# A change to a kernel

A Trainium2 kernel in raw Bass for eight cores. Each change is traced through the code before it is run; then its result is given, and at the end why.

## The inputs

From the reference program:

~~~python
kernel_name = 'mk_recurrent_d1_jaxref_4096_6a0637'
def setup_inputs(seed: int = 0):
    np.random.seed(seed)
    _w = jnp.asarray
    def _L0_attn_setup():
        import math
        import jax, jax.numpy as jnp
        import numpy as np
        B, T, E = (2, 2048, 4096)
        H, HKV = (32, 8)
        DH = E // H
        G = H // HKV
        ROPE_THETA = 500000.0
        ROPE_FACTOR = 32.0
        HI_FREQ_FACTOR = 4.0
        LO_FREQ_FACTOR = 1.0
        ORIG_CTX = 8192
        def _rope_cos_sin(t_len):
            inv_freq = 1.0 / ROPE_THETA ** (jnp.arange(0, DH, 2, dtype=jnp.float32) / DH)
            wavelen = 2.0 * math.pi / inv_freq
            cut_lo = ORIG_CTX / HI_FREQ_FACTOR
            cut_hi = ORIG_CTX / LO_FREQ_FACTOR
            inv_freq = jnp.where(wavelen > cut_hi, inv_freq / ROPE_FACTOR, inv_freq)
            smooth = (ORIG_CTX / wavelen - LO_FREQ_FACTOR) / (HI_FREQ_FACTOR - LO_FREQ_FACTOR)
            smoothed = (1.0 - smooth) * inv_freq / ROPE_FACTOR + smooth * inv_freq
            is_medium = ~(wavelen < cut_hi) & ~(wavelen > cut_lo)
            inv_freq = jnp.where(is_medium, smoothed, inv_freq)
            pos = jnp.arange(t_len, dtype=jnp.float32)
            freqs = pos[:, None] * inv_freq[None, :]
            emb = jnp.concatenate([freqs, freqs], axis=-1)
            return (jnp.cos(emb), jnp.sin(emb))
        def _rotate_half(x):
            x1, x2 = jnp.split(x, 2, axis=-1)
            return jnp.concatenate([-x2, x1], axis=-1)
        key = jax.random.key(seed)
        kx, kq, kk, kv, ko = jax.random.split(key, 5)
        w = lambda k, shape: jax.random.normal(k, shape, jnp.float32) * 0.02
        return {'x': jax.random.normal(kx, (B, T, E), jnp.float32), 'Wq': w(kq, (E, E)), 'Wk': w(kk, (HKV * DH, E)), 'Wv': w(kv, (HKV * DH, E)), 'Wo': w(ko, (E, E))}
    _L0_attn_in = _L0_attn_setup()
    def _L0_ffn_setup():
        import jax, jax.numpy as jnp
        import numpy as np
        ALPHA = 32
        R = 16
        SCALING = ALPHA / R
        key = jax.random.key(seed)
        k1, k2, k3, k4 = jax.random.split(key, 4)
        B_, S, D = (4, 2048, 4096)
        H, r, O = (8, R, 4096)
        x = jax.random.normal(k1, (B_, S, D), dtype=jnp.float32)
        A = jax.random.normal(k2, (H, r, D), dtype=jnp.float32) * 0.02
        Bm = jax.random.normal(k3, (H, O, r), dtype=jnp.float32) * 0.02
        Wr = jax.random.normal(k4, (H, D), dtype=jnp.float32) * 0.02
        br = jnp.zeros((H,), dtype=jnp.float32)
        return {'x': x, 'A': A, 'B': Bm, 'Wr': Wr, 'br': br}
    _L0_ffn_in = _L0_ffn_setup()
    _d = {
        "L0_attn_x": _L0_attn_in["x"],
        "L0_attn_Wq": _L0_attn_in["Wq"],
        "L0_attn_Wk": _L0_attn_in["Wk"],
        "L0_attn_Wv": _L0_attn_in["Wv"],
        "L0_attn_Wo": _L0_attn_in["Wo"],
        "L0_ffn_A": _L0_ffn_in["A"],
        "L0_ffn_B": _L0_ffn_in["B"],
        "L0_ffn_Wr": _L0_ffn_in["Wr"],
        "L0_ffn_br": _L0_ffn_in["br"],
    }
    _x0 = _d["L0_attn_x"]
    _d["L0_attn_x"] = jax.random.normal(jax.random.fold_in(jax.random.key(seed), 1), (8, 2048, 4096), dtype=_x0.dtype)
    del _x0
    return _d
~~~

## The kernel

This version passes the check below. Parts that the changes do not touch are left out, as marked.

~~~python
import math
import numpy as np
from contextlib import ExitStack
import concourse.bass as bass
import concourse.mybir as mybir
from concourse.bass_utils import run_bass_kernel_spmd
F32 = mybir.dt.float32
BF16 = mybir.dt.bfloat16
AF = mybir.ActivationFunctionType
ALU = mybir.AluOpType
AX = mybir.AxisListType
ISQ = 1.0 / math.sqrt(128.0)
LN_EPS = 1e-5
MASKED = -1.0e30
T, E, HKV, GQ = 2048, 4096, 8, 4
NH = HKV * GQ
NEC, TBL, TCH = E // 128, T // 128, T // 512
NSTEP = 16 * NH
LAG = 3
XS = 7
RING = 12
NPR = 7
GROUP_SLICES = (
    [[("Q", 4 * h + 1), ("K", h + 1), ("Q", 4 * h + 2), ("V", h + 1), ("Q", 4 * h + 3), ("Q", 4 * h + 4)]
     for h in range(HKV - 1)]
    + [[("Q", 29), ("Q", 30), ("Q", 31)]]
)
FIRST = 3
SLICES = [("K", 0), ("V", 0), ("A", 0)] + [s for g in GROUP_SLICES for s in g]
NSL = len(SLICES)
LAST_ROW = 50
def piece_table():
    out, base = [], FIRST * 128
    for g, slices in enumerate(GROUP_SLICES):
        chunks = 4 * len(slices)
        halves = 2 * (LAST_ROW if g == HKV - 1 else 64)
        w = [0.0]
        for i in range(halves):
            w.append(w[-1] + 1.0)
        ends = []
        for k in range(1, chunks):
            at = min(range(3, halves - 4, 4), key=lambda i: abs(w[i] / w[-1] - k / chunks))
            ends.append(max(at, ends[-1] + 4 if ends else 3))
        limit = halves - 4 - (halves - 4 - 3) % 4
        for k in range(chunks - 2, -1, -1):
            ends[k] = min(ends[k], limit)
            limit = ends[k] - 4
        ends.append(halves)
        lo = 0
        for k, hi in enumerate(ends):
            for i in range(lo, hi):
                a = round(32 * (w[i] - w[lo]) / (w[hi] - w[lo]))
                b = round(32 * (w[i + 1] - w[lo]) / (w[hi] - w[lo]))
                out.append((base + 32 * k + a, base + 32 * k + b))
            lo = hi
        for i in range(halves, 128):
            out.append((base + 32 * chunks, base + 32 * chunks))
        base += 32 * chunks
    return out
PIECES = piece_table()
ENDS = [[] for _ in range(NSTEP + LAG + 4)]
MIDDLE = {}
USED = {}
for _hs, (_a, _b) in enumerate(PIECES):
    for _m in range(_a, _b):
        if _m % 32 == 31:
            ENDS[_hs // 2].append(_m // 32)
            MIDDLE[_m // 32] = _hs % 2 == 0
        if _m % 128 >= 96 and _m % 4 == 3:
            USED[8 * (_m // 128) + (_m % 32) // 4] = _hs // 2
IN_EIGHTHS = 12
BEFORE = 28
LOADS = [[] for _ in range(NSTEP + LAG + 4)]
for _e in range(BEFORE, 8 * NSL):
    LOADS[max(USED.get(_e - RING, 0), 0)].append(_e)
def unit(s, b):
    hg, r = divmod(s, 16)
    return 24 * hg + (r if r < 8 else 8 + 2 * (r - 8)) + b
def units(s):
    return 1 if s % 16 < 8 else 2
def unit_cols(s, b):
    n = (s % 16 + 1) * 128
    return min(n - 1024 * b, 1024)
NU = 24 * NH
def pv_of(step):
    s0 = step - LAG
    if s0 < 0 or s0 >= NSTEP or s0 % 2 == 0:
        return None
    return s0 // 2
def pvs_before(step):
    return max(0, min(step - LAG, NSTEP) // 2)
def open_chunk(step):
    hs = 2 * step + 1
    if hs >= len(PIECES) or PIECES[hs][0] >= 128 * NSL:
        return None
    return PIECES[hs][0] // 32
def pv_bank(k):
    ci = open_chunk(2 * k + 1 + LAG)
    return k % 2 if ci is None else 1 - ci % 2
def chunk_name(ci):
    kind, i = SLICES[ci // 4]
    return kind, 4 * i + ci % 4
EVENTS = []
for _tc in range(4):
    EVENTS += [("K", _tc), ("Q", _tc)]
EVENTS += [chunk_name(_ci) for _ci in range(4, 4 * NSL) if chunk_name(_ci)[0] != "A"]
EVI = {n: i for i, n in enumerate(EVENTS)}
ROPED, TURNED = {}, {}
for _n in EVENTS:
    if _n[0] == "V":
        TURNED[_n] = ("d_vt%d" % (EVI[_n] % 2), 16 * (len(TURNED) // 2 + 1))
    else:
        ROPED[_n] = len(ROPED) + 1
FIRST8 = [0, 1, 2, 4, 5, 6, 3, 7]
BANK8 = [2, 3, 4, 5, 6, 7, 0, 1]
ORDER = FIRST8 + list(range(8, 4 * NEC))
POS = {n: i for i, n in enumerate(ORDER)}
WBANK = [2, 3, 4, 5, 0, 1]
def w_bank(n):
    return BANK8[POS[n]] if n < 8 else WBANK[(n - 8) % 6]
def b_bank(n):
    return BANK8[POS[n]] if n < 8 else 6 + n % 2
def gt_slot(n):
    return POS[n] % 8
RELOADS = [[] for _ in range(NSTEP + 8)]
for _tc in range(4):
    for _i in range(4):
        _s = max(i for i in range(NSTEP) if 4 * NSL - 4 + _tc in ENDS[i]) + 1 + _i if _tc < 3 else NSTEP
        RELOADS[_s].append((_tc, _i))
RELOADS[NSTEP - 4].append((4, 0))
RELOADS[NSTEP].append((5, 0))
class Sems:
    NAMES = (
        "d_con d_x0 d_x1 d_x2 d_x3 d_x4 d_x5 d_x6 d_s0 d_s1 d_s2 d_s3 d_s4 d_s5 d_s6 d_s7 d_s8 d_s9 d_s10 d_s11 "
        "d_q0a d_q0b d_cs0 d_cs1 d_cs2 d_cs3 d_bc0 d_bc1 d_o00 d_o01 d_o02 d_o03 d_o10 d_o11 d_o12 d_o13 "
        "d_o20 d_o21 d_o22 d_o23 d_lows d_vt0 d_vt1 "
        "d_tr0 d_tr1 d_tr2 d_tr3 d_tr4 d_tr5 d_tr6 d_ctx0 d_ctx1 d_low d_xT0 d_xT1 d_xT2 d_xT3 "
        "d_in0 d_in1 d_in2 d_in3 d_in4 d_in5 d_in6 "
        "d_o0 d_o1 d_o2 d_o3 d_o4 d_o5 d_o6 d_o7 "
        "v_con v_bn v_agg v_rec v_nmr s_std s_aff g_aff t_tr s_xev t_wfree "
        "t_R s_lg t_r1 v_rmx s_rex v_rrc v_rsc t_r2 v_sc8 t_ex s_scE v_lows "
        "t_proj t_q0 s_evac v_rot v_rope t_S v_mx v_nb s_exp v_sum v_rcp v_rhi v_rlo g_diag t_pv v_rb v_ctx "
        "t_B s_silu t_W v_gate g_add"
    ).split()
    def __init__(self, ctx, nc):
        self.h = {n: ctx.enter_context(nc.semaphore(n)) for n in self.NAMES}
    def __getitem__(self, name):
        return self.h[name]
def build_nc():
    nc = bass.Bass("TRN2", target_bir_lowering=False)
    dtt = nc.dram_tensor
    x_tok = dtt("x_tok", [T, E], F32, kind="ExternalInput").ap()
    xT = dtt("xT", [E, T], F32, kind="ExternalInput").ap()
    wq = dtt("wq", [NH * 128, E], F32, kind="ExternalInput").ap()
# ... lines 155 to 170 left out
    with ExitStack() as ctx:
        sb, ps = nc.sbuf_tensor, nc.psum_tensor
        S = Sems(ctx, nc)
# ... lines 174 to 178 left out
        rsw = ctx.enter_context(sb("rsw", [128, 512], BF16))
        id_b = ctx.enter_context(sb("id_b", [128, 128], BF16))
        ones = ctx.enter_context(sb("ones", [128, 128], BF16))
        mask = ctx.enter_context(sb("mask", [128, 128], BF16))
        st = ctx.enter_context(sb("st", [128, 128], F32))
        rhi = ctx.enter_context(sb("rhi", [128, 8], BF16))
        cosb, sinb, lows = wreg[:, 6144:8192], wreg[:, 8192:10240], wreg[:, 8192:10240]
        bigv = big.rearrange("p (c t) -> p c t", t=T)
        with ExitStack() as c1:
            q0w = c1.enter_context(sb("q0w", [128, E], BF16))
            wr_b = c1.enter_context(sb("wr_b", [128, NEC * 8], BF16))
            id_f = c1.enter_context(sb("id_f", [128, 128], F32))
            ee_b = c1.enter_context(sb("ee_b", [8, 128], BF16))
            br_s = c1.enter_context(sb("br_s", [8, 1], F32))
            xb = [c1.enter_context(sb("xb%d" % i, [128, 1024], BF16)) for i in range(3)]
            with ExitStack() as c1x:
                xs = [c1x.enter_context(sb("xs%d" % i, [128, 1024], F32)) for i in range(XS)]
            lg = c1.enter_context(sb("lg", [8, 512], F32))
            rex = c1.enter_context(sb("rex", [128, 64], F32))
            sc8 = c1.enter_context(sb("sc8", [8, T], BF16))
            scE = [c1.enter_context(sb("scE%d" % i, [128, 512], F32)) for i in range(2)]
            lowc = c1.enter_context(sb("lowc", [128, T], BF16))
        with ExitStack() as c2:
            v0 = c2.enter_context(sb("v0", [128, T], BF16))
# ... lines 203 to 212 left out
            _v0 = c3.enter_context(sb("v0_again", [128, T], BF16))
            gt = [c3.enter_context(sb("gt%d" % i, [128, 512], F32)) for i in range(8)]
            w2 = c3.enter_context(sb("w2", [128, E], BF16))
            xt = [c3.enter_context(sb("xt%d" % i, [128, 512], F32)) for i in range(4)]
        kk, vv = [k0, k1], [v0, v1]
        ww = [wreg[:, 0:4096], wreg[:, 4096:8192], w2[:, 0:4096]]
        with ExitStack() as p1:
            tp = [p1.enter_context(ps("tp%d" % i, [128, 1024], BF16)) for i in range(3)]
            kacc = p1.enter_context(ps("kacc", [128, 512], F32))
            qacc = p1.enter_context(ps("qacc", [128, 512], F32))
            racc = p1.enter_context(ps("racc", [128, 512], F32))
            aux0 = p1.enter_context(ps("aux0", [128, 512], F32))
            aux1 = p1.enter_context(ps("aux1", [128, 512], F32))
        with ExitStack() as p2:
            pb = [p2.enter_context(ps("pb%d" % i, [128, 512], F32)) for i in range(2)]
            psS = p2.enter_context(ps("psS", [128, 6 * 512], F32))
        with ExitStack() as p3:
            pw = [p3.enter_context(ps("pw%d" % i, [128, 512], F32)) for i in range(8)]
        SB0 = (0, 53)
        C_EPS, C_RMX, C_RSM, C_RRC = 106, 108, 112, 116
        NM, NB, SM, RS, RC, RL = 0, 12, 24, 40, 48, 56
        def ring_dst(e):
            return wreg[:, (e % RING) * 512:(e % RING) * 512 + 512]
        def ring_w(sl, c):
            o = ((8 * sl + c // 4) % RING) * 512 + (c % 4) * 128
            return wreg[:, o:o + 128]
        def xnt(c, tc):
            return big[:, c * T + tc * 512:c * T + tc * 512 + 512]
        def bc_w(n):
            eb = n // 4
            src = k0 if eb < 16 else v0
            return src[:, eb % 16 * 128:eb % 16 * 128 + 128]
        def load_eighth(e, n):
            if n >= RING:
                sl, j = divmod(n - RING, 8)
                if j == 7:
                    e.wait_ge(S["t_proj"], 4 * sl + 4)
                else:
                    e.wait_ge(S["t_wfree"], 7 * sl + j + 1)
            kind, i = SLICES[n // 8]
            e.dma_start(out=ring_dst(n), in_=wsrc[kind][128 * i:128 * i + 128, 512 * (n % 8):512 * (n % 8) + 512]
                        ).then_inc(S["d_s%d" % (n % RING)], 16)
        def load_tables(e, tc):
            c = slice(512 * tc, 512 * tc + 512)
            e.dma_start(out=cosb[:, c], in_=cos_t[:, c]).then_inc(S["d_cs%d" % tc], 16)
            e.dma_start(out=sinb[:, c], in_=sin_t[:, c]).then_inc(S["d_cs%d" % tc], 16)
        def load_wo(e, eb, part):
            e.dma_start(out=ww[eb % 3][:, 1024 * part:1024 * part + 1024],
                        in_=wo[128 * eb:128 * eb + 128, 1024 * part:1024 * part + 1024]
                        ).then_inc(S["d_o%d%d" % (eb % 3, part)], 16)
        def head_q(s):
            hg, r = divmod(s, 16)
            o = ((4 * hg + r // 4) % 6) * 512 + (r % 4) * 128
            return qr[:, o:o + 128]
        def normalised(e, g):
            tb, q = divmod(g, 4)
            if q in (0, 3):
                e.wait_ge(S["s_aff"], 2 * tb + (1 if q == 0 else 2))
            else:
                e.wait_ge(S["g_aff"], 2 * tb + q)
        def attention_over(e):
            e.wait_ge(S["t_pv"], NSTEP // 2)
            e.wait_ge(S["v_ctx"], NSTEP // 2)
            e.wait_ge(S["d_ctx0"], 16 * NSTEP // 4)
            e.wait_ge(S["d_ctx1"], 16 * NSTEP // 4)
        def run_sync(e):
# ... lines 279 to 296 left out
            for s in range(NSTEP):
# ... lines 298 to 310 left out
                if s == 448 + LAST_ROW + 1:
                    e.wait_ge(S["v_rope"], len(ROPED))
                    e.wait_ge(S["d_low"], 16)
                    e.dma_start(out=lows, in_=lowd[:, :]).then_inc(S["d_lows"], 16)
# ... lines 315 to 321 left out
        def turn_v(e, name):
            h, tc = divmod(name[1], 4)
            e.wait_ge(S["s_evac"], EVI[name] + 1)
            if h >= 2 and tc == 0:
                e.wait_ge(S["t_pv"], 32 * (h - 1))
            e.dma_start_transpose(
                out=vv[h % 2].rearrange("p (j d) -> p j d", d=128)[:, 4 * tc:4 * tc + 4, :],
                in_=raw[EVI[name] % 2][:, :]).then_inc(S[TURNED[name][0]], 16)
        def run_vector(e):
            e.memset(ones[:], 1.0)
            e.memset(st[:, C_EPS:C_EPS + 1], LN_EPS).then_inc(S["v_con"], 1)
            e.wait_ge(S["d_con"], 80)
            e.tensor_copy(id_b[:], id_f[:]).then_inc(S["v_con"], 1)
            e.tensor_copy(wr_b[:], xs[5][:, 0:NEC * 8]).then_inc(S["v_con"], 1)
            e.tensor_copy(mask[:], xs[5][:, 512:640]).then_inc(S["v_con"], 1)
            e.tensor_copy(ee_b[:], xs[5][0:8, 256:384]).then_inc(S["v_con"], 1)
            def stats(tb, q):
                g, b0 = 4 * tb + q, SB0[tb % 2]
                e.wait_ge(S["d_x%d" % (g % XS)], 16 * (g // XS + 1))
                for i in range(2):
                    o = b0 + 12 * q + 6 * i
                    ins = e.bn_stats(st[:, o:o + 6], xs[g % XS][:, 512 * i:512 * i + 512])
                if q == 3:
                    ins.then_inc(S["v_bn"], 1)
            def rope(name):
                kind, n = name
                tc = n % 4
                src = raw[EVI[name] % 2]
                cs, sn = cosb[:, 512 * tc:512 * tc + 512], sinb[:, 512 * tc:512 * tc + 512]
                if kind == "K":
                    h = n // 4
                    dst = kk[h % 2][:, 512 * tc:512 * tc + 512]
                else:
                    dst = qr[:, n % 6 * 512:n % 6 * 512 + 512]
                e.wait_ge(S["s_evac"], EVI[name] + 1)
                if EVI[name] < 8:
                    e.wait_ge(S["d_cs%d" % tc], 32)
                if ROPED[name] > 1:
                    e.wait_ge(S["v_rope"], ROPED[name] - 1)
                e.tensor_tensor(rsw[0:64, :], src[64:128, :], sn[64:128, :], ALU.mult)
                e.tensor_tensor(rsw[64:128, :], src[0:64, :], sn[0:64, :], ALU.mult)
                if kind == "K" and h >= 2:
                    e.wait_ge(S["t_S"], 96 * (h - 1))
                if kind == "Q" and n >= 6:
                    s_old = 16 * ((n - 6) // 4) + 4 * ((n - 6) % 4) + 3
                    e.wait_ge(S["t_S"], unit(s_old, units(s_old) - 1) + 1)
                e.tensor_tensor(dst, src[:], cs, ALU.mult).then_inc(S["v_rot"], 1)
                e.wait_ge(S["v_rot"], ROPED[name])
                e.tensor_tensor(dst, dst, rsw[:], ALU.add).then_inc(S["v_rope"], 1)
            for tb in range(TBL):
                b0 = SB0[tb % 2]
# ... lines 373 to 376 left out
                stats(tb, 2)
                stats(tb, 3)
                e.wait_ge(S["v_bn"], tb + 1)
                e.bn_aggr(st[:, agg:agg + 2], st[:, b0:b0 + 48]).then_inc(S["v_agg"], 1)
                e.wait_ge(S["s_std"], tb + 1)
                e.reciprocal(st[:, rstd:rstd + 1], st[:, std:std + 1]).then_inc(S["v_rec"], 1)
                e.wait_ge(S["v_rec"], tb + 1)
                e.scalar_tensor_tensor(st[:, nmr:nmr + 1], st[:, agg:agg + 1], -1.0, st[:, rstd:rstd + 1],
                                       ALU.mult, ALU.mult).then_inc(S["v_nmr"], 1)
                if i == 3 and tc >= 0:
                    rope(("K", tc))
                if i == 1 and tc >= 1:
                    rope(("Q", tc - 1))
            rope(("Q", 2))
            rope(("K", 3))
            rope(("Q", 3))
            e.wait_ge(S["s_aff"], 2 * TBL)
            e.wait_ge(S["g_aff"], 2 * TBL)
            for tc in range(4):
                e.wait_ge(S["t_r1"], tc + 1)
                e.reduce_max(st[:, C_RMX:C_RMX + 4], aux0[:, 0:32].rearrange("p (a b) -> p a b", b=8),
                             axis=AX.X, negate=True).then_inc(S["v_rmx"], 1)
                e.wait_ge(S["s_rex"], tc + 1)
                e.reciprocal(st[:, C_RRC:C_RRC + 4], st[:, C_RSM:C_RSM + 4]).then_inc(S["v_rrc"], 1)
                e.wait_ge(S["v_rrc"], tc + 1)
                for i in range(4):
                    ins = e.tensor_scalar(rex[:, 32 + 8 * i:40 + 8 * i], rex[:, 8 * i:8 * i + 8],
                                          st[:, C_RRC + i:C_RRC + i + 1], 8.0, ALU.mult, ALU.mult)
                ins.then_inc(S["v_rsc"], 1)
                e.wait_ge(S["t_r2"], tc + 1)
                e.tensor_copy(sc8[:, tc * 512:tc * 512 + 512], aux1[0:8, :]).then_inc(S["v_sc8"], 1)
            for tc in range(4):
                e.wait_ge(S["s_scE"], tc + 1)
                e.wait_ge(S["t_proj"], 8 + tc + 1)
                e.tensor_tensor(lowc[:, tc * 512:tc * 512 + 512], pb[(8 + tc) % 2][:], scE[tc % 2][:],
                                ALU.mult).then_inc(S["v_lows"], 1)
            def row_maximum(s, b):
                u, n = unit(s, b), unit_cols(s, b)
                o = u % 3 * 1024
                e.wait_ge(S["t_S"], u + 1)
                e.reduce_max(st[:, NM + u % 12:NM + u % 12 + 1], psS[:, o:o + n], axis=AX.X,
                             negate=True).then_inc(S["v_mx"], 1)
            for s in range(NSTEP + LAG + 2):
                if s < NSTEP:
                    row_maximum(s, 0)
                if pv_of(s - 1) is not None:
                    k = pv_of(s - 1)
                    e.wait_ge(S["t_pv"], k + 1)
                    if k >= 2:
                        e.wait_ge(S["d_ctx%d" % (k % 2)], 16 * (k // 2))
                    o = pb[pv_bank(k)]
                    if k:
                        e.wait_ge(S["v_ctx"], k)
                    e.tensor_copy(rbs[:], o[:, 256:512]).then_inc(S["v_rb"], 1)
                    e.wait_ge(S["v_rb"], k + 1)
                    e.tensor_tensor(cst[k % 2][:], o[:, 0:256], rbs[:], ALU.mult).then_inc(S["v_ctx"], 1)
                if 1 <= s <= NSTEP:
                    for ci in ENDS[s - 1]:
                        if chunk_name(ci)[0] != "V":
                            rope(chunk_name(ci))
                if s < NSTEP and units(s) == 2:
                    u = unit(s, 1)
                    row_maximum(s, 1)
                    e.wait_ge(S["v_mx"], u + 1)
                    e.tensor_tensor(st[:, NB + s % 12:NB + s % 12 + 1],
                                    st[:, NM + (u - 1) % 12:NM + (u - 1) % 12 + 1],
                                    st[:, NM + u % 12:NM + u % 12 + 1], ALU.min).then_inc(S["v_nb"], 1)
                if s >= 1 and (s - 1) % 2 == 1 and s - 1 < NSTEP:
                    k = (s - 1) // 2
                    u0, u1 = unit(s - 2, 0), unit(s - 1, units(s - 1) - 1)
                    rc = st[:, RC + 2 * (k % 4):RC + 2 * (k % 4) + 2]
                    e.wait_ge(S["s_exp"], u1 + 1)
                    if k >= 4:
                        e.wait_ge(S["g_diag"], k - 3)
                    sm = st[:, SM + u0 % 16:SM + u1 % 16 + 1]
                    if units(s - 1) == 2:
                        rs = st[:, RS + 2 * (k % 4):RS + 2 * (k % 4) + 2]
                        e.reduce_sum(rs, sm.rearrange("p (a b) -> p a b", b=2), axis=AX.X).then_inc(S["v_sum"], 1)
                        e.wait_ge(S["v_sum"], 4 * (k // 8) + k % 8 - 3)
                        e.reciprocal(rc, rs).then_inc(S["v_rcp"], 1)
                    else:
                        e.reciprocal(rc, sm).then_inc(S["v_rcp"], 1)
                    hi = rhi[:, 2 * (k % 4):2 * (k % 4) + 2]
                    e.wait_ge(S["v_rcp"], k + 1)
                    e.tensor_copy(hi, rc).then_inc(S["v_rhi"], 1)
                    e.wait_ge(S["v_rhi"], k + 1)
                    e.tensor_tensor(st[:, RL + 2 * (k % 4):RL + 2 * (k % 4) + 2], rc, hi, ALU.subtract
                                    ).then_inc(S["v_rlo"], 1)
            for p, n in enumerate(ORDER):
                e.wait_ge(S["t_W"], p + 1)
# ... lines 467 to 469 left out
        def run_scalar(e):
            def xevac(g):
                tb, q = divmod(g, 4)
                e.wait_ge(S["t_tr"], g + 1)
                e.copy(bigv[:, 8 * q:8 * q + 8, tb * 128:tb * 128 + 128],
                       tp[g % 3].rearrange("p (c t) -> p c t", t=128)).then_inc(S["s_xev"], 1)
            def norm(g):
                b0 = SB0[g // 4 % 2]
                if g >= 3:
                    e.wait_ge(S["t_tr"], g - 2)
                e.activation(xb[g % 3][:], xs[g % XS][:], AF.Identity, bias=st[:, b0 + 52:b0 + 53],
                             scale=st[:, b0 + 51:b0 + 52]).then_inc(S["s_aff"], 1)
            def evac(name, bank):
                i = EVI[name]
                if i >= 2:
                    old = EVENTS[i - 2]
                    if old[0] == "V":
                        e.wait_ge(S[TURNED[old][0]], TURNED[old][1])
                    else:
                        e.wait_ge(S["v_rope"], ROPED[old])
                e.activation(raw[i % 2][:], bank[:], AF.Copy, bias=0.0,
                             scale=ISQ if name[0] == "K" else 1.0).then_inc(S["s_evac"], 1)
            def evac_k0(tc):
                e.wait_ge(S["t_proj"], tc + 1)
                evac(("K", tc), kacc)
            def evac_q0(tc):
                e.wait_ge(S["t_q0"], tc + 1)
                evac(("Q", tc), qacc)
            def evac_ring(ci):
                e.wait_ge(S["t_proj"], ci + 1)
                evac(chunk_name(ci), pb[ci % 2])
            e.wait_ge(S["v_con"], 1)
            for tb in range(TBL):
                b0 = SB0[tb % 2]
                i, tc = tb % 4, tb // 4 - 1
                e.wait_ge(S["v_agg"], tb + 1)
                e.activation(st[:, b0 + 50:b0 + 51], st[:, b0 + 49:b0 + 50], AF.Sqrt,
                             bias=st[:, C_EPS:C_EPS + 1], scale=1.0).then_inc(S["s_std"], 1)
                e.wait_ge(S["v_nmr"], tb + 1)
                norm(4 * tb)
                if tb:
                    xevac(4 * tb - 1)
                norm(4 * tb + 3)
                xevac(4 * tb)
                xevac(4 * tb + 1)
                xevac(4 * tb + 2)
                if i == 2 and tc >= 0:
                    evac_k0(tc)
                if i == 0 and tc >= 1:
                    evac_q0(tc - 1)
            xevac(4 * TBL - 1)
            evac_q0(2)
            evac_k0(3)
            evac_q0(3)
            e.wait_ge(S["d_con"], 80)
            for tc in range(4):
                e.wait_ge(S["t_R"], tc + 1)
                e.activation(lg[:], racc[0:8, :], AF.Identity, bias=br_s[:, 0:1], scale=1.0).then_inc(S["s_lg"], 1)
                evac_ring(4 + tc)
                e.wait_ge(S["v_rmx"], tc + 1)
                for i in range(4):
                    ins = e.activation(rex[:, 8 * i:8 * i + 8], aux0[:, 8 * i:8 * i + 8], AF.Exp,
                                       bias=st[:, C_RMX + i:C_RMX + i + 1], scale=1.0,
                                       accum_out=st[:, C_RSM + i:C_RSM + i + 1])
                ins.then_inc(S["s_rex"], 1)
            for tc in range(4):
                e.wait_ge(S["t_ex"], tc + 1)
                if tc >= 2:
                    e.wait_ge(S["v_lows"], tc - 1)
                e.activation(scE[tc % 2][:], aux0[:], AF.Copy, bias=0.0, scale=1.0).then_inc(S["s_scE"], 1)
            e.wait_ge(S["d_low"], 16)
            for s in range(NSTEP + 2):
                if s < NSTEP:
                    hg, r = divmod(s, 16)
                    for ci in ENDS[s]:
                        if MIDDLE[ci]:
                            evac_ring(ci)
                    for b in range(units(s)):
                        u, n = unit(s, b), unit_cols(s, b)
                        if units(s) == 1:
                            e.wait_ge(S["v_mx"], u + 1)
                            bias = st[:, NM + u % 12:NM + u % 12 + 1]
                        else:
                            e.wait_ge(S["v_nb"], 8 * hg + r - 7)
                            bias = st[:, NB + s % 12:NB + s % 12 + 1]
                        if u >= NPR:
                            e.wait_ge(S["d_tr%d" % (u % NPR)], 16 * (u // NPR))
                        e.activation(pr[u % NPR][:, 0:n], psS[:, u % 3 * 1024:u % 3 * 1024 + n], AF.Exp,
                                     bias=bias, scale=1.0, accum_out=st[:, SM + u % 16:SM + u % 16 + 1]
                                     ).then_inc(S["s_exp"], 1)
                    for ci in ENDS[s]:
                        if not MIDDLE[ci]:
# ... lines 562 to 571 left out
            for p in range(8):
                n = ORDER[p]
                e.wait_ge(S["t_B"], p + 1)
                if p < 2:
                    e.wait_ge(S["t_S"], NU)
                else:
                    u = max(u for u in range(NU - NPR, NU) if u % NPR == p - 2)
# ... lines 579 to 597 left out
            for j in range(8):
                e.wait_ge(S["d_o%d" % j], 16 * NEC // 2)
        def store_context(e, k):
            hg, kh = divmod(k, 8)
            e.wait_ge(S["v_ctx"], k + 1)
            e.dma_start(out=ctxs[hg * 128:hg * 128 + 128, kh * 256:kh * 256 + 256],
                        in_=cst[k % 2][:]).then_inc(S["d_ctx%d" % (k % 2)], 16)
        def silu(e, n):
            e.activation(gt[gt_slot(n)][:], pw[b_bank(n)][:], AF.Silu, bias=0.0, scale=2.0).then_inc(S["s_silu"], 1)
        def reload(e, tc, i):
            e.wait_ge(S["t_proj"], 4 * NSL - 3 + tc)
            e.wait_ge(S["d_ctx0"], 16 * 4 * 28)
            e.wait_ge(S["d_ctx1"], 16 * 4 * 28)
            e.dma_start(out=bigv[:, 7 * i:7 * i + 7, tc * 512:tc * 512 + 512],
                        in_=ctxs[896 * i:896 * i + 896, tc * 512:tc * 512 + 512].rearrange("(c p) t -> p c t", p=128)
                        ).then_inc(S["d_in%d" % tc], 16)
        def reload_heads(e, lo, hi, t0, t1, i):
            e.wait_ge(S["t_proj"], 4 * NSL)
            e.wait_ge(S["d_ctx0"], 64 * hi)
            e.wait_ge(S["d_ctx1"], 64 * hi)
            e.dma_start(out=bigv[:, lo:hi, t0:t1],
                        in_=ctxs[128 * lo:128 * hi, t0:t1].rearrange("(c p) t -> p c t", p=128)
                        ).then_inc(S["d_in%d" % i], 16)
        def run_gpsimd(e):
            for tb in range(TBL):
                b0 = SB0[tb % 2]
                if tb < 2:
                    for i in range(4):
                        load_eighth(e, 4 * tb + i)
                if tb == 2 or tb == 3:
                    c = slice(2048 * (tb - 2), 2048 * (tb - 2) + 2048)
                    e.dma_start(out=q0w[:, c], in_=wq[0:128, c]).then_inc(S["d_q0a" if tb == 2 else "d_q0b"], 16)
                if 4 <= tb < 8:
                    load_tables(e, tb - 4)
                if 8 <= tb < 12:
                    load_eighth(e, tb)
                e.wait_ge(S["v_nmr"], tb + 1)
                for q in (1, 2):
                    g = 4 * tb + q
                    if g >= 3:
                        e.wait_ge(S["t_tr"], g - 2)
# ... lines 639 to 642 left out
            for s in range(NSTEP + LAG + 2):
                if s >= 2 and (s - 2) % 2 == 1 and s - 2 < NSTEP:
                    k = (s - 2) // 2
                    e.wait_ge(S["v_rlo"], k + 1)
                    if k >= 2:
                        e.wait_ge(S["t_pv"], k - 1)
                    for t in range(2):
                        c = 2 * (k % 4) + t
                        e.tensor_scalar(dhi[k % 2][:, 128 * t:128 * t + 128], id_b[:], st[:, RC + c:RC + c + 1], 0.0,
                                        ALU.mult, ALU.add)
                        ins = e.tensor_scalar(dlo[k % 2][:, 128 * t:128 * t + 128], id_b[:],
                                              st[:, RL + c:RL + c + 1], 0.0, ALU.mult, ALU.add)
                    ins.then_inc(S["g_diag"], 1)
                for n in LOADS[s]:
                    load_eighth(e, n)
                if s == 448 + 40:
                    e.wait_ge(S["t_S"], 96 * (HKV - 1))
                    e.wait_ge(S["t_pv"], 32 * (HKV - 1))
                    e.dma_start(out=k0[:, :], in_=bcat[:, 0:2048]).then_inc(S["d_bc0"], 16)
                    e.dma_start(out=v0[:, :], in_=bcat[:, 2048:4096]).then_inc(S["d_bc1"], 16)
                i = s - (448 + LAST_ROW + 1)
                if 0 <= i < 8:
                    if i == 0:
                        e.wait_ge(S["t_proj"], 4 * NSL)
                        e.wait_ge(S["v_rope"], len(ROPED))
                    load_wo(e, i % 2, i // 2)
            for p, n in enumerate(ORDER):
# ... lines 670 to 680 left out
        def run_tensor(e):
            def product(bank, sl, tc, c):
                if tc == 0 and c % 4 == 0:
                    n = 8 * sl + c // 4
                    e.wait_ge(S["d_s%d" % (n % RING)], 16 * (n // RING + 1))
                ins = e.matmul(bank[:], ring_w(sl, c), xnt(c, tc), start=(c == 0), stop=(c == NEC - 1))
                if c == NEC - 1:
                    ins.then_inc(S["t_proj"], 1)
                elif tc == 3 and c % 4 == 3:
                    ins.then_inc(S["t_wfree"], 1)
            def first_k(tc, c):
                if c == 0 and tc:
                    e.wait_ge(S["s_evac"], EVI[("K", tc - 1)] + 1)
                product(kacc, 0, tc, c)
            def first_q(tc, c):
                if c == 0 and tc:
                    e.wait_ge(S["s_evac"], EVI[("Q", tc - 1)] + 1)
                if tc == 0 and c % 16 == 0:
                    e.wait_ge(S["d_q0a" if c == 0 else "d_q0b"], 16)
                ins = e.matmul(qacc[:], q0w[:, c * 128:c * 128 + 128], xnt(c, tc),
                               start=(c == 0), stop=(c == NEC - 1))
                if c == NEC - 1:
                    ins.then_inc(S["t_q0"], 1)
            def ring_chunk(ci, lo, hi):
                if lo == 0:
                    if ci >= 6:
                        before = chunk_name(ci - 2)
                        if before[0] == "A":
                            e.wait_ge(S["v_lows"], before[1] + 1)
                        else:
                            e.wait_ge(S["s_evac"], EVI[before] + 1)
                for c in range(lo, hi):
                    product(pb[ci % 2], ci // 4, ci % 4, c)
            e.wait_ge(S["v_con"], 2)
            for tb in range(TBL):
                tc = tb // 4 - 1
                for q in range(4):
                    g = 4 * tb + q
                    normalised(e, g)
                    if g >= 3:
                        e.wait_ge(S["s_xev"], g - 2)
                    for i in range(8):
                        ins = e.transpose(tp[g % 3][:, i * 128:i * 128 + 128], xb[g % 3][:, i * 128:i * 128 + 128],
                                          id_b[:])
                    ins.then_inc(S["t_tr"], 1)
                    if tc >= 0:
                        m = 4 * (4 * (tb % 4) + q)
                        if m == 0:
                            e.wait_ge(S["s_xev"], 16 * (tc + 1))
                        for i in range(m, m + 4):
                            if i < 32:
                                first_k(tc, i)
                            else:
                                first_q(tc, i - 32)
            e.wait_ge(S["s_xev"], 4 * TBL)
            for c in range(NEC):
                first_k(3, c)
            for c in range(NEC):
                first_q(3, c)
            e.wait_ge(S["v_con"], 5)
            def router_back(tc):
                e.wait_ge(S["v_rsc"], tc + 1)
                for i in range(4):
                    ins = e.transpose(aux1[0:8, i * 128:i * 128 + 128], rex[:, 32 + 8 * i:40 + 8 * i], id_f[:])
                ins.then_inc(S["t_r2"], 1)
            for tc in range(4):
                if tc:
                    e.wait_ge(S["s_lg"], tc)
                for c in range(NEC):
                    ins = e.matmul(racc[0:8, :], wr_b[:, c * 8:c * 8 + 8], xnt(c, tc),
                                   start=(c == 0), stop=(c == NEC - 1))
                ins.then_inc(S["t_R"], 1)
                if tc:
                    if tc >= 2:
# ... lines 755 to 758 left out
                for i in range(4):
                    ins = e.transpose(aux0[:, 8 * i:8 * i + 8], lg[0:8, i * 128:i * 128 + 128], id_f[0:8, 0:8])
                ins.then_inc(S["t_r1"], 1)
            for tc in range(4):
                if tc == 0:
                    ring_chunk(8, 0, 16)
                    e.wait_ge(S["v_sc8"], 3)
                    router_back(3)
                    ring_chunk(8, 16, 24)
                    e.wait_ge(S["v_sc8"], 4)
                else:
                    ring_chunk(8 + tc, 0, 16)
                    e.wait_ge(S["s_scE"], tc)
                e.matmul(aux0[:], ee_b[:], sc8[:, tc * 512:tc * 512 + 512], start=True, stop=True
                         ).then_inc(S["t_ex"], 1)
                ring_chunk(8 + tc, 24 if tc == 0 else 16, 32)
            def scores(s, b):
                hg, r = divmod(s, 16)
                u, n = unit(s, b), unit_cols(s, b)
                if u >= 3:
                    e.wait_ge(S["s_exp"], u - 2)
                if b == 0:
                    e.wait_ge(S["v_rope"], max(ROPED[("Q", 4 * hg + r // 4)], ROPED[("K", 4 * (hg // 4) + r // 4)]))
                for i in range(0, n, 512):
                    w = min(512, n - i)
                    o = u % 3 * 1024 + i
                    diagonal = b == units(s) - 1 and i + w == n
                    ins = e.matmul(psS[:, o:o + w], head_q(s), kk[hg // 4 % 2][:, 1024 * b + i:1024 * b + i + w],
                                   start=True, stop=not diagonal)
                    if diagonal:
                        ins = e.matmul(psS[:, o + w - 128:o + w], id_b[:], mask[:], start=False, stop=True)
                ins.then_inc(S["t_S"], 1)
            def contexts(k):
                hg, kh = divmod(k, 8)
                s0 = 2 * k + 1
                ci = open_chunk(s0 + LAG)
                if k:
                    e.wait_ge(S["v_ctx"], k)
                last = 4 * NSL - 1 if ci is None else ci - 1
                name = chunk_name(last)
                if name[0] == "A":
                    e.wait_ge(S["v_lows"], name[1] + 1)
                else:
                    e.wait_ge(S["s_evac"], EVI[name] + 1)
                turned, count = TURNED[("V", 4 * (hg // 4) + (2 * kh + 1) // 4)]
                e.wait_ge(S[turned], count)
                for u in range(unit(s0 - 1, 0), unit(s0, units(s0) - 1) + 1):
                    e.wait_ge(S["d_tr%d" % (u % NPR)], 16 * (u // NPR + 1))
                o = pb[pv_bank(k)]
                e.wait_ge(S["g_diag"], k + 1)
                e.matmul(o[:, 256:512], ones[:], dhi[k % 2][:], start=True, stop=False)
                e.matmul(o[:, 256:512], ones[:], dlo[k % 2][:], start=False, stop=True)
                v, p = vv[hg // 4 % 2], pt[k % 2]
                for j in range(2 * kh + 2):
                    lo = 128 if j == 2 * kh + 1 else 0
                    ins = e.matmul(o[:, lo:256], v[:, j * 128:j * 128 + 128], p[:, j * 256 + lo:j * 256 + 256],
                                   start=(j == 0), stop=(j == 2 * kh + 1))
                ins.then_inc(S["t_pv"], 1)
            def pieces(hs):
                if hs >= len(PIECES):
                    return
                a, b = PIECES[hs]
                if a < b:
                    if a % 32 == 0 and pvs_before(hs // 2 + hs % 2):
                        e.wait_ge(S["v_ctx"], pvs_before(hs // 2 + hs % 2))
                    ring_chunk(a // 32, a % 32, a % 32 + b - a)
            def b_product(n):
                if n == ORDER[0]:
                    e.wait_ge(S["d_bc0"], 16)
                    e.wait_ge(S["d_bc1"], 16)
                    e.wait_ge(S["d_lows"], 16)
                tc = n % 4
                e.matmul(pw[b_bank(n)][:], bc_w(n), lows[:, tc * 512:tc * 512 + 512], start=True, stop=True
                         ).then_inc(S["t_B"], 1)
# ... lines 833 to 917 left out
def _slabs(w, n, m):
    f = np.asarray(w, np.float32).reshape(n, m, NEC, 128)
    return np.ascontiguousarray(f.transpose(0, 3, 2, 1).reshape(n * 128, NEC * m))
# ... lines 921 to 924 left out
        wq=_slabs(Wq, NH, 128), wk=_slabs(Wk, HKV, 128), wv=_slabs(Wv, HKV, 128), wo=_slabs(Wo, NEC, 128),
# ... lines 926 to 941 left out
def kernel(L0_attn_x, L0_attn_Wq, L0_attn_Wk, L0_attn_Wv, L0_attn_Wo,
           L0_ffn_A, L0_ffn_B, L0_ffn_Wr, L0_ffn_br):
    x = np.asarray(L0_attn_x, np.float32)
    in_maps = make_inputs(x, L0_attn_Wq, L0_attn_Wk, L0_attn_Wv, L0_attn_Wo,
                          L0_ffn_A, L0_ffn_B, L0_ffn_Wr, L0_ffn_br)
    nc = build_nc()
    res = run_bass_kernel_spmd(nc, in_maps, core_ids=list(range(len(in_maps))))
    out = np.stack([np.asarray(r["outT"], np.float32).T for r in res.results])
    return np.ascontiguousarray(out)
~~~

## The check

Each version is built for the chip and then run in the instruction-level simulator with its race detector on. The run must end, and the outputs must be finite and agree with the reference within bounds. A version can fail by a data race, a semaphore race, a deadlock, NaN or inf, wrong values, a read of memory that it has not written, or a refusal by the build. The simulator fills memory that was never written with NaN and refuses most reads of bytes that still belong to an earlier tile.

## Change 1, to the kernel above

~~~diff
--- before.py
+++ after.py
@@ -17,7 +17,7 @@
 NEC, TBL, TCH = E // 128, T // 128, T // 512
 NSTEP = 16 * NH
 LAG = 3
-XS = 7
+XS = 9
 RING = 12
 NPR = 7
 GROUP_SLICES = (
@@ -25,8 +25,8 @@
      for h in range(HKV - 1)]
     + [[("Q", 29), ("Q", 30), ("Q", 31)]]
 )
-FIRST = 3
-SLICES = [("K", 0), ("V", 0), ("A", 0)] + [s for g in GROUP_SLICES for s in g]
+FIRST = 4
+SLICES = [("K", 0), ("V", 0), ("A", 0), ("Q", 0)] + [s for g in GROUP_SLICES for s in g]
 NSL = len(SLICES)
 LAST_ROW = 50
 def piece_table():
@@ -69,7 +69,7 @@
         if _m % 128 >= 96 and _m % 4 == 3:
             USED[8 * (_m // 128) + (_m % 32) // 4] = _hs // 2
 IN_EIGHTHS = 12
-BEFORE = 28
+BEFORE = 36
 LOADS = [[] for _ in range(NSTEP + LAG + 4)]
 for _e in range(BEFORE, 8 * NSL):
     LOADS[max(USED.get(_e - RING, 0), 0)].append(_e)
@@ -102,7 +102,7 @@
     return kind, 4 * i + ci % 4
 EVENTS = []
 for _tc in range(4):
-    EVENTS += [("K", _tc), ("Q", _tc)]
+    EVENTS += [("K", _tc)]
 EVENTS += [chunk_name(_ci) for _ci in range(4, 4 * NSL) if chunk_name(_ci)[0] != "A"]
 EVI = {n: i for i, n in enumerate(EVENTS)}
 ROPED, TURNED = {}, {}
@@ -131,15 +131,15 @@
 RELOADS[NSTEP].append((5, 0))
 class Sems:
     NAMES = (
-        "d_con d_x0 d_x1 d_x2 d_x3 d_x4 d_x5 d_x6 d_s0 d_s1 d_s2 d_s3 d_s4 d_s5 d_s6 d_s7 d_s8 d_s9 d_s10 d_s11 "
-        "d_q0a d_q0b d_cs0 d_cs1 d_cs2 d_cs3 d_bc0 d_bc1 d_o00 d_o01 d_o02 d_o03 d_o10 d_o11 d_o12 d_o13 "
+        "d_con d_x0 d_x1 d_x2 d_x3 d_x4 d_x5 d_x6 d_x7 d_x8 d_s0 d_s1 d_s2 d_s3 d_s4 d_s5 d_s6 d_s7 d_s8 d_s9 d_s10 d_s11 "
+        "d_cs0 d_cs1 d_cs2 d_cs3 d_bc0 d_bc1 d_o00 d_o01 d_o02 d_o03 d_o10 d_o11 d_o12 d_o13 "
         "d_o20 d_o21 d_o22 d_o23 d_lows d_vt0 d_vt1 "
         "d_tr0 d_tr1 d_tr2 d_tr3 d_tr4 d_tr5 d_tr6 d_ctx0 d_ctx1 d_low d_xT0 d_xT1 d_xT2 d_xT3 "
         "d_in0 d_in1 d_in2 d_in3 d_in4 d_in5 d_in6 "
         "d_o0 d_o1 d_o2 d_o3 d_o4 d_o5 d_o6 d_o7 "
         "v_con v_bn v_agg v_rec v_nmr s_std s_aff g_aff t_tr s_xev t_wfree "
         "t_R s_lg t_r1 v_rmx s_rex v_rrc v_rsc t_r2 v_sc8 t_ex s_scE v_lows "
-        "t_proj t_q0 s_evac v_rot v_rope t_S v_mx v_nb s_exp v_sum v_rcp v_rhi v_rlo g_diag t_pv v_rb v_ctx "
+        "t_proj s_evac v_rot v_rope t_S v_mx v_nb s_exp v_sum v_rcp v_rhi v_rlo g_diag t_pv v_rb v_ctx "
         "t_B s_silu t_W v_gate g_add"
     ).split()
     def __init__(self, ctx, nc):
@@ -185,7 +185,6 @@
         cosb, sinb, lows = wreg[:, 6144:8192], wreg[:, 8192:10240], wreg[:, 8192:10240]
         bigv = big.rearrange("p (c t) -> p c t", t=T)
         with ExitStack() as c1:
-            q0w = c1.enter_context(sb("q0w", [128, E], BF16))
             wr_b = c1.enter_context(sb("wr_b", [128, NEC * 8], BF16))
             id_f = c1.enter_context(sb("id_f", [128, 128], F32))
             ee_b = c1.enter_context(sb("ee_b", [8, 128], BF16))
@@ -219,7 +218,7 @@
         with ExitStack() as p1:
             tp = [p1.enter_context(ps("tp%d" % i, [128, 1024], BF16)) for i in range(3)]
             kacc = p1.enter_context(ps("kacc", [128, 512], F32))
-            qacc = p1.enter_context(ps("qacc", [128, 512], F32))
+            _free = p1.enter_context(ps("free", [128, 512], F32))
             racc = p1.enter_context(ps("racc", [128, 512], F32))
             aux0 = p1.enter_context(ps("aux0", [128, 512], F32))
             aux1 = p1.enter_context(ps("aux1", [128, 512], F32))
@@ -354,7 +353,7 @@
                 else:
                     dst = qr[:, n % 6 * 512:n % 6 * 512 + 512]
                 e.wait_ge(S["s_evac"], EVI[name] + 1)
-                if EVI[name] < 8:
+                if EVI[name] < 4:
                     e.wait_ge(S["d_cs%d" % tc], 32)
                 if ROPED[name] > 1:
                     e.wait_ge(S["v_rope"], ROPED[name] - 1)
@@ -383,13 +382,10 @@
                 e.wait_ge(S["v_rec"], tb + 1)
                 e.scalar_tensor_tensor(st[:, nmr:nmr + 1], st[:, agg:agg + 1], -1.0, st[:, rstd:rstd + 1],
                                        ALU.mult, ALU.mult).then_inc(S["v_nmr"], 1)
-                if i == 3 and tc >= 0:
-                    rope(("K", tc))
                 if i == 1 and tc >= 1:
-                    rope(("Q", tc - 1))
-            rope(("Q", 2))
+                    rope(("K", tc - 1))
+            rope(("K", 2))
             rope(("K", 3))
-            rope(("Q", 3))
             e.wait_ge(S["s_aff"], 2 * TBL)
             e.wait_ge(S["g_aff"], 2 * TBL)
             for tc in range(4):
@@ -410,6 +406,8 @@
                 e.wait_ge(S["t_proj"], 8 + tc + 1)
                 e.tensor_tensor(lowc[:, tc * 512:tc * 512 + 512], pb[(8 + tc) % 2][:], scE[tc % 2][:],
                                 ALU.mult).then_inc(S["v_lows"], 1)
+            for tc in range(4):
+                rope(("Q", tc))
             def row_maximum(s, b):
                 u, n = unit(s, b), unit_cols(s, b)
                 o = u % 3 * 1024
@@ -492,9 +490,6 @@
             def evac_k0(tc):
                 e.wait_ge(S["t_proj"], tc + 1)
                 evac(("K", tc), kacc)
-            def evac_q0(tc):
-                e.wait_ge(S["t_q0"], tc + 1)
-                evac(("Q", tc), qacc)
             def evac_ring(ci):
                 e.wait_ge(S["t_proj"], ci + 1)
                 evac(chunk_name(ci), pb[ci % 2])
@@ -513,14 +508,11 @@
                 xevac(4 * tb)
                 xevac(4 * tb + 1)
                 xevac(4 * tb + 2)
-                if i == 2 and tc >= 0:
-                    evac_k0(tc)
                 if i == 0 and tc >= 1:
-                    evac_q0(tc - 1)
+                    evac_k0(tc - 1)
             xevac(4 * TBL - 1)
-            evac_q0(2)
+            evac_k0(2)
             evac_k0(3)
-            evac_q0(3)
             e.wait_ge(S["d_con"], 80)
             for tc in range(4):
                 e.wait_ge(S["t_R"], tc + 1)
@@ -537,6 +529,8 @@
                 if tc >= 2:
                     e.wait_ge(S["v_lows"], tc - 1)
                 e.activation(scE[tc % 2][:], aux0[:], AF.Copy, bias=0.0, scale=1.0).then_inc(S["s_scE"], 1)
+            for ci in range(12, 16):
+                evac_ring(ci)
             e.wait_ge(S["d_low"], 16)
             for s in range(NSTEP + 2):
                 if s < NSTEP:
@@ -624,9 +618,6 @@
                 if tb < 2:
                     for i in range(4):
                         load_eighth(e, 4 * tb + i)
-                if tb == 2 or tb == 3:
-                    c = slice(2048 * (tb - 2), 2048 * (tb - 2) + 2048)
-                    e.dma_start(out=q0w[:, c], in_=wq[0:128, c]).then_inc(S["d_q0a" if tb == 2 else "d_q0b"], 16)
                 if 4 <= tb < 8:
                     load_tables(e, tb - 4)
                 if 8 <= tb < 12:
@@ -692,15 +683,6 @@
                 if c == 0 and tc:
                     e.wait_ge(S["s_evac"], EVI[("K", tc - 1)] + 1)
                 product(kacc, 0, tc, c)
-            def first_q(tc, c):
-                if c == 0 and tc:
-                    e.wait_ge(S["s_evac"], EVI[("Q", tc - 1)] + 1)
-                if tc == 0 and c % 16 == 0:
-                    e.wait_ge(S["d_q0a" if c == 0 else "d_q0b"], 16)
-                ins = e.matmul(qacc[:], q0w[:, c * 128:c * 128 + 128], xnt(c, tc),
-                               start=(c == 0), stop=(c == NEC - 1))
-                if c == NEC - 1:
-                    ins.then_inc(S["t_q0"], 1)
             def ring_chunk(ci, lo, hi):
                 if lo == 0:
                     if ci >= 6:
@@ -724,19 +706,14 @@
                                           id_b[:])
                     ins.then_inc(S["t_tr"], 1)
                     if tc >= 0:
-                        m = 4 * (4 * (tb % 4) + q)
+                        m = 2 * (4 * (tb % 4) + q)
                         if m == 0:
                             e.wait_ge(S["s_xev"], 16 * (tc + 1))
-                        for i in range(m, m + 4):
-                            if i < 32:
-                                first_k(tc, i)
-                            else:
-                                first_q(tc, i - 32)
+                        for i in range(m, m + 2):
+                            first_k(tc, i)
             e.wait_ge(S["s_xev"], 4 * TBL)
             for c in range(NEC):
                 first_k(3, c)
-            for c in range(NEC):
-                first_q(3, c)
             e.wait_ge(S["v_con"], 5)
             def router_back(tc):
                 e.wait_ge(S["v_rsc"], tc + 1)
@@ -772,6 +749,8 @@
                 e.matmul(aux0[:], ee_b[:], sc8[:, tc * 512:tc * 512 + 512], start=True, stop=True
                          ).then_inc(S["t_ex"], 1)
                 ring_chunk(8 + tc, 24 if tc == 0 else 16, 32)
+            for ci in range(12, 16):
+                ring_chunk(ci, 0, 32)
             def scores(s, b):
                 hg, r = divmod(s, 16)
                 u, n = unit(s, b), unit_cols(s, b)
~~~

### Trace

1. The hunks in order.
- `XS` goes from 7 to 9: two more F32 `xs` tiles, indices `g % 9`, semaphores `d_x7` and `d_x8`.
- `FIRST = 4` and a fourth slice `("Q", 0)`: chunks 12 to 15 become Q0 to Q3, and the piece base becomes 512.
- `BEFORE = 36`: ring eighths 28 to 35 leave `LOADS`.
- `EVENTS` starts K0, K1, K2, K3, then V0 to V3, then Q0 to Q3. This moves `EVI`, the `raw` parity and `ROPED`.
- `d_q0a`, `d_q0b`, `t_q0`, `q0w` and `qacc` go; `_free` holds the old PSUM bank.
- `rope` waits for tables only when `EVI < 4`.
- Vector: K ropes move to `i == 1 and tc >= 1`; Q ropes follow the `lowc` loop.
- Scalar: `evac_k0(tc)` at `i == 2` is removed; `evac_k0(tc - 1)` now stands at `i == 0 and tc >= 1`; chunks 12 to 15 are evacuated after `scE`.
- GpSimd: the `q0w` loads go.
- Tensor: `first_q` goes; `first_k` runs two products per transposed group instead of four; ring chunks 12 to 15 are added before the scores.

2. Space for `XS = 9`. Two tiles of 1024 F32 add 8192 bytes per partition; `q0w`, 4096 BF16, gives back 8192. The peak of `c1` is unchanged. Every new semaphore name is in `NAMES`, two are added and three removed, so the total falls by one.

3. Does the ring feed chunks 12 to 15? They read eighths 24 to 31, and `load_eighth` for n = 24 has n - RING = 12, so sl = 1, j = 4, and it waits `t_wfree >= 12`. For n = 31 it is 19: sl 2, j 3, `t_wfree >= 18`. Both counts come from slices 1 and 2, which Tensor computes earlier. The loop that uses `BEFORE` lies in left-out lines of `run_gpsimd`, and nothing more is claimed of it.

4. PSUM for the new ring chunks. `ring_chunk(12)` has `before` = chunk 10 = ("A", 2) and waits `v_lows >= 3`; chunk 13 waits `v_lows >= 4`; chunk 14 waits `s_evac >= EVI[("Q", 0)] + 1` = 9. Each of these is raised by work that does not follow the waiter, as `evac_ring(12)` precedes. The wait on `v_lows >= 4` also orders the last Scalar read of `aux0` (Vector waited `s_scE >= 4`) before any score writes that bank. This is closed by `e.wait_ge(S["v_lows"], before[1] + 1)`.

5. Does a Q rope lack its table wait? Vector has already waited `d_cs0` to `d_cs3` in the four K ropes, on the same queue, before it reaches `rope(("Q", tc))`. The narrower condition `EVI[name] < 4` loses nothing.

6. Now the first phase, Tensor against Scalar. `kacc` is one bank, and `first_k` says `if c == 0 and tc: e.wait_ge(S["s_evac"], EVI[("K", tc - 1)] + 1)`.
- Tensor: tb = 4 to 7 has tc = 0, m = 0, 2, ... 30, so 32 products are finished at tb = 7, q = 3, and `t_proj` is 1.
- Tensor at tb = 8: tc = 1, q = 0, g = 32. It transposes group 32, making `t_tr` 33. Then m = 0, it waits `s_xev >= 32`, and calls `first_k(1, 0)`, which waits `s_evac >= 1`.
The question is whether Scalar can raise `s_evac` to 1 from here.

7. Scalar, with the only K evacuation inside the loop under `if i == 0 and tc >= 1`.
- At tb = 4, tc = 0, so the condition fails; at tb = 5, 6 and 7, i is 1, 2 and 3. None evacuates.
- At tb = 8, i = 0 and tc = 1, so `evac_k0(0)` runs, but last in the body. Before it stand `norm(32)`, `xevac(31)`, `norm(35)`, `xevac(32)`, `xevac(33)` and `xevac(34)`.
- `xevac(31)` needs `t_tr >= 32`: met, so `s_xev` becomes 32 and Tensor passes its m == 0 wait.
- `norm(35)` needs `t_tr >= 33`: met after group 32.
- `xevac(32)` needs `t_tr >= 33`: met. `xevac(33)` needs `t_tr >= 34`, the transposes of group 33.
Group 33 belongs to Tensor's q = 1 at tb = 8, which is issued after `first_k(1, 0)`.

8. Could anything let Tensor pass? The increments of `s_evac` are all in `evac`, which is Scalar code; the Trainium skill's architecture page says that each engine has its own instruction stream and that engines meet only through semaphores. The skill's PSUM page calls Scalar's queue strict FIFO, so `evac_k0(0)` cannot overtake `xevac(33)`. Its TensorE page allows only weight loads to be pulled ahead, while matmuls keep program order; a transpose is a matmul in transpose mode, so group 33 cannot overtake the blocked product either. The cycle is: Tensor waits `s_evac >= 1`, Scalar waits `t_tr >= 34`, and each is the only supplier of the other.

9. Does the old order have the same cycle? There, four products per group finished K(tc) by i = 1, `evac_k0(tc)` came at i = 2, and the next `first_k` began only at the following i = 0. A half quarter of slack existed, and the changed code removes it: K now fills all four blocks and its evacuation sits behind three transposes of the next quarter.

10. The remaining places, briefly. With `q0w` gone, `v0`, first in `c2`, lies over `wr_b` and `id_f` if `c2` starts where `c1` did. `turn_v` writes `v0[:, 0:512]` after only `s_evac`, while later router matmuls still read `wr_b` and transposes read `id_f`. That looks like a second fault, a data race, but it belongs to the router phase, beyond tb = 8. The `raw` reuse is guarded by `EVENTS[i - 2]` and holds.

11. Weighing. The stop at tb = 8 does not depend on timing: both waits are reached on every schedule, and no other increment can serve them. It is also met well before the possible overwrite of `wr_b`. The build sees no refused operand in the printed lines. The forecast is that the run stops with Tensor at `first_k(1, 0)` and Scalar at `xevac(33)`, a deadlock.

Verdict before the run: it deadlocks (chance of passing: 3 in 100).

### Result

The version deadlocked.

~~~text
DeadlockException: Deadlock detected!
simulate(): machine quiescent with 5 timeline(s) still parked — deadlock:
  Core 0: ACT waits for PE, PE waits for ACT.
  Core 0: ACT is stuck at I-10309 (EventSemaphore, just before kernel.py:472): t_tr (Sem180) is 33 and must be >= 34. PE I-17900 (Matmult, kernel.py:705) would add 1, but comes 12 instructions after I-17888, where PE is stuck; 30 more instructions would add to it.
  Core 0: PE is stuck at I-17888 (EventSemaphore, just before kernel.py:677): s_evac (Sem196) is 0 and must be >= 1. ACT I-10314 (Activation, kernel.py:488) would add 1, but comes 5 instructions after I-10309, where ACT is stuck; 191 more instructions would add to it.
  Core 0: SP is stuck at I-132 (EventSemaphore, just before kernel.py:290): s_aff (Sem178) is 18 and must be >= 19. ACT I-10319 (Activation, kernel.py:478) would add 1, but comes 10 instructions after I-10309, where ACT is stuck; 13 more instructions would add to it.
  Core 0: PL is stuck at I-14634 (EventSemaphore, just before kernel.py:630): v_nmr (Sem176) is 9 and must be >= 10. DVE I-2733 (TensorScalarPtr, kernel.py:383) would add 1, but comes 3 instructions after I-2730, where DVE is stuck; 6 more instructions would add to it.
  Core 0: DVE is stuck at I-2730 (EventSemaphore, just before kernel.py:381): s_std (Sem177) is 9 and must be >= 10. ACT I-10316 (Activation, kernel.py:501) would add 1, but comes 7 instructions after I-10309, where ACT is stuck; 6 more instructions would add to it.
~~~

## Trying a fix

Steps 6 to 8 found this fault: ACT waits at `xevac(33)` for `t_tr` 34 and is at 33, while PE waits in `first_k(1, 0)` for `s_evac` 1 and is at 0. The K evacuation must precede `xevac(4 * tb + 1)`. Step 10's overlay fault is also mended: `xb` takes `q0w`'s place under `v0`.

~~~diff
--- before.py
+++ after.py
@@ -186,9 +186,9 @@
         bigv = big.rearrange("p (c t) -> p c t", t=T)
         with ExitStack() as c1:
+            xb = [c1.enter_context(sb("xb%d" % i, [128, 1024], BF16)) for i in range(3)]
             wr_b = c1.enter_context(sb("wr_b", [128, NEC * 8], BF16))
             id_f = c1.enter_context(sb("id_f", [128, 128], F32))
             ee_b = c1.enter_context(sb("ee_b", [8, 128], BF16))
             br_s = c1.enter_context(sb("br_s", [8, 1], F32))
-            xb = [c1.enter_context(sb("xb%d" % i, [128, 1024], BF16)) for i in range(3)]
             with ExitStack() as c1x:
                 xs = [c1x.enter_context(sb("xs%d" % i, [128, 1024], F32)) for i in range(XS)]
@@ -507,8 +507,8 @@
                 norm(4 * tb + 3)
                 xevac(4 * tb)
+                if i == 0 and tc >= 1:
+                    evac_k0(tc - 1)
                 xevac(4 * tb + 1)
                 xevac(4 * tb + 2)
-                if i == 0 and tc >= 1:
-                    evac_k0(tc - 1)
             xevac(4 * TBL - 1)
             evac_k0(2)
~~~

At tb = 8 and 12 the evacuation needs only products already finished, so `s_evac` rises before Scalar asks for the next transpose. The three `xb` tiles hold 6144 bytes, more than the 4096 of `v0`, and their last transposes precede the first V evacuation. The space total is unchanged. The risk is a left-out tile of `c2` that is written before the router tables and `lowc` are dead; the `d_low` wait makes that unlikely. Chance of passing: 83 in 100.

The patched version passed the check.

The run confirms that the order and the layout together pass; neither hunk was run alone, and the patched version was not run on a chip. The moved `evac_k0(tc - 1)` cures the cycle, adds no wait and gives up no part of the change. Directly after `xevac(4 * tb - 1)` would also do. No run shows that the `xb` hunk is needed.

## Why change 1 failed

The deciding rule is that engines run their streams in order and meet only through semaphores; it comes from the code and the Trainium skill's architecture, PSUM and TensorE pages. Before the change, `evac_k0(tc)` at `i == 2` stood ahead of the quarter whose first product waits for it. A chip would hang too: the skill's page on hangs lists unsatisfiable waits as a cause.

The trace in hindsight. The forecast was right, and steps 6 and 7 decided it.

Step 10's second fault was not shown by a run, since the stop came first. If `c2` starts where `c1` did, `v0` (4096 bytes) would also cover `ee_b` and `br_s`, which the step omitted, and part of `xb`. In the patched version the three `xb` tiles come first in `c1`. Step 10 rests on a conditional `c2` start, and the caller of `turn_v` is in left-out lines. Step 3's placing of the `BEFORE` loop in `run_gpsimd` also rests on left-out lines, and it passes over the printed `LOADS` loop, which uses `BEFORE` too.

To carry over. When an accumulator's work is spread over more loop blocks so that it ends just before its next group starts, check that its evacuation on the other engine does not stand behind a wait on work issued after the next group's first product.
